# A change to a kernel

A Trainium2 kernel in Tile for eight cores. Each change is traced through the code before it is run; then its result is given, and at the end why.

## The inputs

From the reference program:

~~~python
kernel_name = 'mk_adaln_d1_jaxref_r4_ea2fef'
~~~

The reference program's inputs, by name, type and shape, before any split over the cores:

~~~text
L0_attn_x: bfloat16 [8, 512, 256]
L0_attn_ln_gamma: bfloat16 [256]
L0_attn_ln_beta: bfloat16 [256]
L0_attn_W_in: bfloat16 [1024, 256]
L0_attn_conv_w: bfloat16 [512, 1, 4]
L0_attn_conv_b: bfloat16 [512]
L0_attn_W_out: bfloat16 [256, 512]
L0_attn_A: bfloat16 [16, 16]
L0_attn_Bm: bfloat16 [16, 512]
L0_attn_Cm: bfloat16 [16, 512]
L0_ffn_w1: bfloat16 [8, 256, 1024]
L0_ffn_b1: bfloat16 [8, 1024]
L0_ffn_w2: bfloat16 [8, 1024, 256]
L0_ffn_b2: bfloat16 [8, 256]
L0_ffn_wr: bfloat16 [256, 8]
L0_ffn_br: bfloat16 [8]
L0_c: bfloat16 [8, 256]
L0_wmod: bfloat16 [256, 1536]
~~~

## The kernel

This version passes the check below. Parts that the changes do not touch are left out, as marked.

~~~python
import concourse.bass as bass
import concourse.tile as tile
from concourse import mybir
from concourse.libnrt import PhysicalAddress, get_dma_mask_from_physical, logical_to_physical_core_id
from concourse.kernels.custom_comms.operand import DstId, remote_transfer
BF = mybir.dt.bfloat16
FH = mybir.dt.float16
F32 = mybir.dt.float32
I32 = mybir.dt.int32
U32 = mybir.dt.uint32
ET = mybir.EngineType
OP = mybir.AluOpType
AF = mybir.ActivationFunctionType
AX = mybir.AxisListType
EPS = 1e-5
KEEP = set("""b1 erow x2 xh fin ident identh onesH iota_h pcol gsb mT c1T gT gb2 vals slot P gate pcol_i vec ot_0 ot_1""".split()) | {
    f"w{m}_{e}" for m in (1, 2) for e in range(8)}
CORES = ("core_a", "core_b", "hbm")
def input_shard_spec():
    return {
        "L0_attn_x": (CORES, None, None),
        "L0_c": (CORES, None),
    }
def kernel(tc, ins, outs):
    nc = tc.nc
    x_d, c_d, wmod_d = ins["L0_attn_x"], ins["L0_c"], ins["L0_wmod"]
# ... lines 27 to 29 left out
    with ExitStack() as ctx:
        cp = ctx.enter_context(tc.tile_pool(name="cp", bufs=1))
        every = cp.tile([128, 4, 8, 256], BF, name="every")
        actx = ExitStack()
        cur = {"p": cp}
        def T(name, shape, dt=F32):
            return (cp if name in KEEP else cur["p"]).tile(shape, dt, name=name)
        cur["p"] = actx.enter_context(tc.tile_pool(name="ap", bufs=1))
        wp = actx.enter_context(tc.tile_pool(name="wp", bufs=2))
        c_row = T("c_row", [1, 256], BF)
        nc.sync.dma_start(out=c_row[:], in_=c_d[:, :])
        x = T("x", [128, 4, 256], BF)
        nc.sync.dma_start(out=x[:], in_=x_d[0, :, :].rearrange("(j p) d -> p j d", p=128))
        wmod = T("wmod", [128, 2, 1536], BF)
        wmod_v = wmod_d[:, :].rearrange("(k p) n -> p k n", p=128)
        nc.sync.dma_start(out=wmod[:, :, 0:512], in_=wmod_v[:, :, 0:512])
        win = T("win", [128, 8, 256], BF)
# ... lines 47 to 49 left out
        bm = T("bm", [16, 512], BF)
        nc.sync.dma_start(out=bm[:], in_=ins["L0_attn_Bm"][:, :])
        nc.sync.dma_start(out=wmod[:, :, 512:1536], in_=wmod_v[:, :, 512:1536])
        wout = T("wout", [128, 2, 512], BF)
# ... lines 54 to 57 left out
        vrow = T("vrow", [20, 128], BF)
# ... lines 59 to 61 left out
        wr = T("wr", [128, 2, 8], BF)
        nc.sync.dma_start(out=wr[:], in_=ins["L0_ffn_wr"][:, :].rearrange("(k p) e -> p k e", p=128))
        cm = T("cm", [128, 512], BF)
        convb_h = T("convb_h", [128, 4], BF)
        nc.sync.dma_start(out=convb_h[:], in_=ins["L0_attn_conv_b"][:].rearrange("(p q) -> p q", p=128))
        br = T("br", [1, 8], BF)
# ... lines 68 to 74 left out
        onesb = T("onesb", [128, 128], BF)
        nc.vector.memset(onesb[:], 1.0)
        onesf = T("onesf", [128, 128])
# ... lines 78 to 80 left out
        ident = T("ident", [128, 128], BF)
# ... lines 82 to 84 left out
        sel = T("sel", [16, 128])
# ... lines 86 to 91 left out
        zbt = T("zbt", [128, 2, 240], BF)
        nc.gpsimd.memset(zbt[:, :, 0:112], 0.0)
        z2 = T("z2", [128, 240], BF)
# ... lines 95 to 102 left out
        nc.scalar.dma_start(out=cm[0:16, :], in_=ins["L0_attn_Cm"][:, :])
# ... lines 104 to 109 left out
        vec = T("vec", [128, 20])
        gam, bet = vec[:, 16:18], vec[:, 18:20]
        def rstd_of(var, name, between=()):
            between = list(between)
            def gap():
                if between:
                    between.pop(0)()
            n = var.shape[-1]
            ve, yi, t, r = T(name + "v", [128, n]), T(name + "i", [128, n], I32), T(name + "t", [128, n]), T(name, [128, n])
            nc.vector.tensor_scalar_add(ve[:], var, EPS)
            gap()
            nc.vector.tensor_scalar(out=yi[:], in0=ve[:].bitcast(I32), scalar1=-0.5, scalar2=1597463007.0, op0=OP.mult, op1=OP.add)
            y = yi[:].bitcast(F32)
            for _ in range(2):
                gap()
                nc.vector.tensor_mul(t[:], y, y)
                gap()
                nc.vector.scalar_tensor_tensor(out=t[:], in0=t[:], scalar=-0.5, in1=ve[:], op0=OP.mult, op1=OP.mult)
                gap()
                nc.vector.scalar_tensor_tensor(out=r[:], in0=t[:], scalar=1.5, in1=y, op0=OP.add, op1=OP.mult)
                y = r[:]
            while between:
                gap()
            return r
        def stats(dst, src):
            st = wp.tile([128, 6], F32, name="bnst", bufs=4)
            nc.vector.bn_stats(out=st[:], in_=src)
            return lambda: nc.vector.bn_aggr(out=dst, in_=st[:])
        def gatefix(out, g, name):
            sg, ab = T(name + "s", list(g.shape)), T(name + "a", list(g.shape))
            nc.vector.tensor_scalar(out=sg[:], in0=g, scalar1=0.0, scalar2=2.0, op0=OP.is_ge, op1=OP.mult)
            nc.vector.scalar_tensor_tensor(out=ab[:], in0=g, scalar=-1.0, in1=g, op0=OP.mult, op1=OP.max)
            nc.vector.tensor_scalar_max(ab[:], ab[:], 0.25)
            nc.vector.scalar_tensor_tensor(out=out, in0=sg[:], scalar=-1.0, in1=ab[:], op0=OP.add, op1=OP.mult)
        with tc.tile_pool(name="pa", bufs=1, space=bass.MemoryType.PSUM) as pa:
            def MM():
                return pa.tile([128, 512], F32, name="mm", bufs=8)
            def TR():
                return MM()[:].bitcast(BF)[:, 0:512]
            def SM():
                return MM()[:, 0:128]
            wps = MM()
            def spin(n, after=None):
                if after is not None:
                    nc.tensor.matmul(wps[0:4, 0:4], after, after, start=True, stop=True)
                for _ in range(n):
                    nc.tensor.matmul(wps[:], ident[:], ident[:].unsqueeze(1).broadcast_to([128, 4, 128]), start=True, stop=True)
            S = T("S", [128, 2, 128])
# ... lines 158 to 162 left out
            mrow, m8row, m64row = T("mrow", [16, 144]), T("m8row", [16, 128]), T("m64row", [16, 112])
            def power(k):
                ps = SM()
                nc.tensor.matmul(ps[0:16, 0:16], pw[k - 1][:, 16:32], pw[k - 1][:, 0:16], start=True, stop=True)
                nc.tensor.matmul(ps[0:16, 16:32], pw[k - 1][:, 0:16], pw[k - 1][:, 16:32], start=True, stop=True)
                nc.scalar.copy(pw[k][:], ps[0:16, 0:32])
            def modmm(o, c0, w):
                n = 0
                for s_ in (S_hi, S_lo):
                    for k in range(2):
                        nc.tensor.matmul(o, s_[:, k, :], wmod[:, k, c0:c0 + w], start=(n == 0), stop=(n == 3))
                        n += 1
            def row(r, k, have, take):
                ps = SM()
                nc.tensor.matmul(ps[0:16, 0:take * 16], pw[k][:, 0:16], r[:, 0:take * 16], start=True, stop=True)
                return lambda: nc.scalar.copy(r[:, have * 16:(have + take) * 16], ps[0:16, 0:take * 16])
            winT = T("winT", [128, 2, 8, 128], BF)
            def wint(hh, k):
                ps = TR()
                for q in range(4):
                    nc.tensor.transpose(ps[:, q * 128:(q + 1) * 128], win[:, hh * 4 + q, k * 128:(k + 1) * 128], ident[:])
                return lambda: nc.scalar.copy(winT[:, k, hh * 4:hh * 4 + 4, :].rearrange("p q n -> p (q n)"), ps[:])
# ... lines 185 to 187 left out
            convwf = T("convwf", [128, 16])
            def mkdiag(lo, hi):
                for i in range(lo, hi):
                    nc.gpsimd.tensor_scalar(out=diag[:, i, :], in0=ident[:], scalar1=convwf[:, i:i + 1], scalar2=None, op0=OP.mult)
# ... lines 192 to 217 left out
            rs1 = rstd_of(mv1[:, :, 1], "rs1", [lambda: None] * 5 + [lambda: nc.vector.tensor_scalar_add(ca1, psm[:, 256:512], 1.0)])
# ... lines 219 to 228 left out
            power(4)
            r2 = row(mrow, 2, 4, 4)
            w00()
            r2()
            nc.vector.tensor_scalar(out=u[:, 0, :], in0=x[:, 0, :], scalar1=mv1[:, 0, 0:1], scalar2=rs1[:, 0:1],
                                    op0=OP.subtract, op1=OP.mult)
            def norm1(j):
                nc.scalar.activation(u[:, j, :], x[:, j, :], AF.Identity, bias=nb1[:, j:j + 1], scale=rs1[:, j:j + 1])
            norm1(3)
            norm1(1)
            mkdiag(0, 5)
            nc.gpsimd.tensor_mul(h[:, 3, :], u[:, 3, :], ca1)
            nc.gpsimd.tensor_add(h[:, 3, :], h[:, 3, :], sa)
            mkdiag(5, 16)
# ... lines 243 to 246 left out
            norm1(2)
# ... lines 248 to 250 left out
            spin(1)
# ... lines 252 to 257 left out
            spin(1)
            def hmul(j):
                nc.vector.tensor_mul(h[:, j, :], u[:, j, :], ca1)
            def hadd(j):
                nc.vector.tensor_add(h[:, j, :], h[:, j, :], sa)
# ... lines 263 to 279 left out
            spin(1)
            bmT = T("bmT", [128, 4, 16], BF)
            psb = TR()
            for q in range(4):
                nc.tensor.transpose(psb[:, q * 16:(q + 1) * 16], bm[:, q:512:4], ident[0:16, 0:16])
            nc.scalar.copy(bmT[:].rearrange("p q s -> p (q s)"), psb[:, 0:64])
            power(8)
            ra = row(m64row, 7, 2, 2)
            ra()
            btl = T("btl", [16, 256])
            psb2 = MM()
            for q in range(4):
                nc.tensor.matmul(psb2[0:16, 0:256], bmT[:, q, :], win[:, q, :], start=(q == 0), stop=(q == 3))
            nc.scalar.copy(btl[:], psb2[0:16, 0:256])
            rb = row(m64row, 8, 4, 3)
            rb()
            psg = MM()
            modmm(psg[:, 0:256], 512, 256)
            ps2 = SM()
            nc.tensor.matmul(ps2[:, 0:128], sel[:], m8row[:], start=True, stop=True)
            nc.scalar.copy(z2[:, 112:240], ps2[:, 0:128])
            z3 = T("z3", [128, 112], BF)
            ps3 = SM()
            nc.tensor.matmul(ps3[:, 0:112], sel[:], m64row[:], start=True, stop=True)
            nc.scalar.copy(z3[:], ps3[:, 0:112])
            psv = TR()
            nc.tensor.transpose(psv[:, 0:20], vrow[0:20, :], ident[0:20, 0:20])
            nc.scalar.copy(vec[:], psv[:, 0:20])
            psT = SM()
            for c in range(12):
                for k in range(2):
                    nc.tensor.matmul(psT[:, c * 2:c * 2 + 2], wmod[:, k, c * 128:(c + 1) * 128], Sc[:, k, :], start=(k == 0), stop=(k == 1))
            for k in range(2):
                ps = SM()
                nc.tensor.matmul(ps[:, 0:128], btl[:, k * 128:(k + 1) * 128], mrow[:, 0:128], start=True, stop=True)
                nc.scalar.copy(zbt[:, k, 112:240], ps[:, 0:128])
# ... lines 316 to 326 left out
            for j in (1, 3):
                nc.scalar.activation(hn[:, j, :], h[:, j, :], AF.Identity, bias=nb2[:, j:j + 1], scale=rs2[:, j:j + 1])
            spin(8)
            psx = [TR(), TR()]
            for j in (0, 2, 1, 3):
                for k in range(2):
                    nc.tensor.transpose(psx[k][:, j * 128:(j + 1) * 128], hn[:, j, k * 128:(k + 1) * 128], ident[:])
                if j in (0, 2):
                    spin(1)
            spin(2)
            nc.vector.tensor_scalar(out=xnT[:, 0, :], in0=psx[0][:], scalar1=gam[:, 0:1], scalar2=bet[:, 0:1], op0=OP.mult, op1=OP.add)
            nc.scalar.activation(xnT[:, 1, :], psx[1][:], AF.Identity, bias=bet[:, 1:2], scale=gam[:, 1:2])
            def xproj(q):
                ps = MM()
                for k in range(2):
                    nc.tensor.matmul(ps[:], winT[:, k, q, :], xnT[:, k, :], start=(k == 0), stop=(k == 1))
                if q % 2:
                    nc.vector.tensor_copy(xp[:, q, 3:515], ps[:])
                else:
                    nc.scalar.copy(xp[:, q, 3:515], ps[:])
# ... lines 347 to 349 left out
            def zproj(q):
                psz = MM()
                for k in range(2):
                    nc.tensor.matmul(psz[:], winT[:, k, 4 + q, :], xnT[:, k, :], start=(k == 0), stop=(k == 1))
                nc.scalar.activation(tz[:, q, :], psz[:], AF.Tanh, scale=0.5)
            def conv(q):
                psc = MM()
                for tap in range(4):
                    nc.tensor.matmul(psc[:], diag[:, q * 4 + tap, :], xp[:, q, tap:tap + 512], start=(tap == 0), stop=(tap == 3))
                nc.scalar.activation(xc[:, q, :], psc[:], AF.Silu, bias=convb[:, q:q + 1])
            xproj(0)
            xproj(1)
# ... lines 362 to 372 left out
            s2 = T("s2", [128, 8], BF)
# ... lines 374 to 378 left out
            gaf = T("gaf", [128, 256])
# ... lines 380 to 397 left out
            zproj(0)
            conv(1)
            ps = MM()
# ... lines 401 to 419 left out
            mT = T("mT", [128, 12])
            nc.vector.reduce_sum(mT[:], psT[:, 0:24].rearrange("p (c v) -> p c v", v=2), axis=AX.X)
            conv(2)
            saT, sbT = mT[:, 0:2], mT[:, 6:8]
            c1T = T("c1T", [128, 2, 2])
            nc.vector.tensor_scalar_add(c1T[:], mT[:].rearrange("p (a b k) -> p a b k", a=2, b=3)[:, :, 1, :], 1.0)
            ca1T, cb1T = c1T[:, 0, :], c1T[:, 1, :]
            gT = T("gT", [128, 2, 2])
            gatefix(gT[:], mT[:].rearrange("p (a b k) -> p a b k", a=2, b=3)[:, :, 2, :], "gfc")
            gaT, gbT = gT[:, 0, :], gT[:, 1, :]
            woutT = T("woutT", [128, 4, 256], BF)
            def woutt(k):
                ps = TR()
                for q in range(4):
                    nc.tensor.transpose(ps[:, q * 128:(q + 1) * 128], wout[:, k, q:512:4], ident[:])
                nc.vector.tensor_tensor(out=woutT[:, :, k * 128:(k + 1) * 128], in0=ps[:].rearrange("p (q n) -> p q n", q=4),
                                        in1=gw[:, k * 128:(k + 1) * 128].unsqueeze(1).broadcast_to([128, 4, 128]), op=OP.mult)
            xT = T("xT", [128, 2, 512], BF)
            def xtr(k):
                ps = TR()
                for j in range(4):
                    nc.tensor.transpose(ps[:, j * 128:(j + 1) * 128], x[:, j, k * 128:(k + 1) * 128], ident[:])
                nc.scalar.copy(xT[:, k, :], ps[:])
            def bc8(v):
                return v.unsqueeze(2).broadcast_to([128, 2, 8])
            C = T("C", [128, 2, 32])
            wg, wg2 = T("wg", [128, 2, 8]), T("wg2", [128, 2, 8])
            rA, rG = T("rA", [128, 2, 2, 16], BF), T("rG", [128, 2, 2, 8], BF)
            brf = T("brf", [1, 8])
            kc = T("kc", [128, 4, 8])
            nc.vector.tensor_tensor(out=C[:, :, 0:8], in0=wr[:], in1=bc8(cb1T), op=OP.mult)
            nc.vector.tensor_tensor(out=C[:, :, 24:32], in0=wr[:], in1=bc8(sbT), op=OP.mult)
            nc.vector.tensor_tensor(out=wg[:], in0=C[:, :, 0:8], in1=bc8(gaT), op=OP.mult)
            nc.vector.tensor_copy(brf[:], br[:])
            woutt(0)
            nc.vector.tensor_tensor(out=C[:, :, 8:16], in0=wg[:], in1=bc8(ca1T), op=OP.mult)
            nc.vector.tensor_tensor(out=C[:, :, 16:24], in0=wg[:], in1=bc8(saT), op=OP.mult)
            nc.vector.tensor_scalar_mul(wg2[:], wg[:], 0.5)
            zproj(2)
            nc.vector.tensor_copy(rA[:, :, 0, :], C[:, :, 0:16])
            nc.vector.tensor_copy(rG[:, :, 0, :], wg2[:])
            nc.vector.tensor_sub(rA[:, :, 1, :], C[:, :, 0:16], rA[:, :, 0, :])
            nc.vector.tensor_sub(rG[:, :, 1, :], wg2[:], rG[:, :, 0, :])
            conv(3)
            xtr(0)
# ... lines 465 to 468 left out
            xtr(1)
# ... lines 470 to 482 left out
            def gate(q):
                psy = MM()
                nc.tensor.matmul(psy[:], ident[:], xc[:, q, :], start=True, stop=False)
                nc.tensor.matmul(psy[:], cm[:, q:512:4], state_f, start=False, stop=True)
                nc.vector.scalar_tensor_tensor(out=yT[:, q, :], in0=tz[:, q, :], scalar=1.0, in1=psy[:], op0=OP.add, op1=OP.mult)
# ... lines 488 to 490 left out
            psk = SM()
            for k in range(2):
                nc.tensor.matmul(psk[:, 0:32], onesf[:], C[:, k, :], start=(k == 0), stop=False)
            nc.tensor.matmul(psk[:, 24:32], onesf[0:1, :], brf[:], start=False, stop=True)
            nc.scalar.copy(kc[:].rearrange("p a e -> p (a e)"), psk[:, 0:32])
            csum, csp, cst, lb = [kc[:, i, :].unsqueeze(1).broadcast_to([128, 4, 8]) for i in range(4)]
            psw = SM()
            for q in range(4):
                for k in range(2):
                    nc.tensor.matmul(psw[:, q * 16:(q + 1) * 16], wout[:, k, q:512:4], rG[:, k].rearrange("p v e -> p (v e)"),
                                     start=(k == 0), stop=(k == 1))
            psX = SM()
            for j in range(4):
                for k in range(2):
                    nc.tensor.matmul(psX[:, j * 32:(j + 1) * 32], xT[:, k, j * 128:(j + 1) * 128], rA[:, k].rearrange("p v e -> p (v e)"),
                                     start=(k == 0), stop=(k == 1))
            gate(2)
            ww, wwb = T("ww", [128, 4, 8]), T("wwb", [128, 4, 2, 8], BF)
            XW = T("XW", [128, 4, 16])
            nc.vector.reduce_sum(ww[:], psw[:, 0:64].rearrange("p (q v e) -> p q e v", q=4, v=2), axis=AX.X)
            nc.vector.reduce_sum(XW[:], psX[:].rearrange("p (j v e) -> p j e v", j=4, v=2), axis=AX.X)
            nc.vector.tensor_copy(wwb[:, :, 0, :], ww[:])
            gate(3)
            nc.vector.tensor_sub(wwb[:, :, 1, :], ww[:], wwb[:, :, 0, :])
            nc.scalar.activation(warm[:], onesf[0:1, 0:8], AF.Gelu)
            def tok(v):
                return v.unsqueeze(2).broadcast_to([128, 4, 8])
# ... lines 518 to 520 left out
            def outp(j, q):
                nc.tensor.matmul(pxj[j], yT[:, q, j * 128:(j + 1) * 128], woutT[:, q, :], start=(q == 0 and j % 2 == 0), stop=False,
                                 skip_group_check=True)
                nc.tensor.matmul(psl[:, j * 16:(j + 1) * 16], yT[:, q, j * 128:(j + 1) * 128],
                                 wwb[:, q].rearrange("p v e -> p (v e)"), start=(q == 0 and j == 0), stop=(q == 3),
                                 skip_group_check=True)
# ... lines 527 to 541 left out
            for j in range(4):
# ... lines 543 to 551 left out
            spin(6, mv3[:].rearrange("p j v -> p (j v)")[:, 0:4])
# ... lines 553 to 558 left out
            spin(8, rs3[:])
# ... lines 560 to 572 left out
            spin(4, mx[:, 3, 0:4])
# ... lines 574 to 577 left out
            ixf = T("ixf", [128, 4])
            nc.vector.tensor_copy(ixf[:], ix[:, :, 0])
            oc = T("oc", [128, 4, 16], BF)
            i8b = iota8[:].unsqueeze(1).broadcast_to([128, 4, 8])
            ixb = ixf[:].unsqueeze(2).broadcast_to([128, 4, 8])
            nc.vector.tensor_tensor(out=oc[:, :, 0:8], in0=i8b, in1=ixb, op=OP.is_equal)
            nc.vector.tensor_tensor(out=oc[:, :, 8:16], in0=i8b, in1=ixb, op=OP.is_gt)
            psr = SM()
            for j in range(4):
                for i in range(j):
                    nc.tensor.matmul(psr[:, j * 8:(j + 1) * 8], onesb[:], oc[:, i, 0:8], start=(i == 0), stop=False)
                nc.tensor.matmul(psr[:, j * 8:(j + 1) * 8], before[:], oc[:, j, 0:8], start=(j == 0), stop=True)
            pst = SM()
# ... lines 591 to 593 left out
            tot = T("tot", [128, 16])
            nc.vector.tensor_copy(tot[:], pst[:, 0:16])
            vals = T("vals", [1, 16], I32)
            nc.vector.tensor_scalar_max(vals[:, 0:8], tot[0:1, 0:8], 1.0)
            sl3 = T("sl3", [128, 4, 8])
            nc.vector.tensor_tensor(out=sl3[:], in0=psr[:, 0:32].rearrange("p (j e) -> p j e", j=4),
                                    in1=tot[:, 8:16].unsqueeze(1).broadcast_to([128, 4, 8]), op=OP.add)
            nc.vector.tensor_copy(vals[:, 8:16], tot[0:1, 8:16])
            nc.vector.tensor_mul(sl3[:], sl3[:], oc[:, :, 0:8])
            slot = T("slot", [128, 4])
            pcol = T("pcol", [128, 4])
            nc.vector.tensor_copy(pcol[:], pcol_i[:])
            nc.vector.reduce_sum(slot[:], sl3[:], axis=AX.X)
            gb2 = T("gb2", [128, 8, 2])
            nc.vector.tensor_scalar_mul(gb2[:, :, 0], vec[:, 0:16:2], gbT[:, 0:1])
            P = T("P", [128, 4, 512], BF)
            for j in range(4):
                nc.vector.tensor_scalar(out=P[:, j, :], in0=iota_h[:], scalar1=slot[:, j:j + 1], scalar2=None, op0=OP.is_equal)
            nc.vector.tensor_scalar_mul(gb2[:, :, 1], vec[:, 1:16:2], gbT[:, 1:2])
# ... lines 613 to 616 left out
            nc.vector.tensor_scalar(out=gsb[:, 0, 0:512], in0=pg[0][:], scalar1=cb1T[:, 0:1], scalar2=sbT[:, 0:1],
# ... lines 618 to 620 left out
        cur["p"] = ctx.enter_context(tc.tile_pool(name="mp", bufs=1, reuse_waits="tile"))
        wp = ctx.enter_context(tc.tile_pool(name="wm", bufs=2, reuse_waits="tile"))
        why = "counts of 512 tokens computed on this core"
        _, vn = nc.values_load_multi_w_load_instructions(vals[0:1, 0:8], engines=[ET.PE, ET.Activation, ET.DVE], min_val=1, max_val=512,
                                                         skip_runtime_bounds_check_because=why)
        _, vb = nc.values_load_multi_w_load_instructions(vals[0:1, 8:16], engines=[ET.DVE], min_val=0, max_val=512,
                                                         skip_runtime_bounds_check_because=why)
        for e in range(8):
            nc.tensor.move_shape([nc.tensor.shape_register(e)], [[(1, vn[e]), (1, 1), (1, 1), (1, 1)]])
            nc.scalar.move_shape([nc.scalar.shape_register(e)], [[(1, vn[e]), (512, 2), (1, 1), (1, 1)]])
            nc.vector.move_shape([nc.vector.shape_register(e)], [[(1, vn[e]), (1, 1), (1, 1), (1, 1)]])
        OT = T("OT", [128, 2, 1024], BF)
        PT = T("PT", [128, 4, 512], BF)
        slr = T("slr", [128, 512], FH)
        with tc.tile_pool(name="pm", bufs=1, space=bass.MemoryType.PSUM) as pm:
            def W(dt=F32):
                return pm.tile([128, 2, 512], F32, name="w", bufs=3)
            def Q():
                return pm.tile([128, 512], F32, name="q", bufs=2)
            hms, ges = {}, {}
            def window(e):
                ges[e] = wp.tile([128, 2, 512], BF, name="ge", bufs=3)
                nc.vector.tensor_copy(ges[e][:], gsb[:, :, bass.ds(vb[e], 512)])
            def up(e):
                g = ges.pop(e)
                r = nc.tensor.shape_register(e)
                ra = nc.scalar.shape_register(e)
                hm = wp.tile([128, 8, 512], BF, name="hm", bufs=2)
                hms[e] = hm
                for i2 in range(4):
                    ph = W()
                    for u_ in range(2):
                        i = i2 * 2 + u_
                        nc.tensor.matmul(ph[:, u_, :].shape_from_register(r), b1[:, i * 128:(i + 1) * 128],
                                         erow[:, e, :].shape_from_register(r), start=True, stop=False)
                        for k in range(2):
                            nc.tensor.matmul(ph[:, u_, :].shape_from_register(r), W1[e][:, k, i * 128:(i + 1) * 128],
                                             g[:, k, :].shape_from_register(r), start=False, stop=(k == 1))
                    nc.scalar.activation(hm[:, i2 * 2:i2 * 2 + 2, :].shape_from_register(ra), ph[:].shape_from_register(ra), AF.Gelu)
# ... lines 660 to 673 left out
            window(0)
# ... lines 675 to 677 left out
            identh = T("identh", [128, 128], FH)
            onesH = T("onesH", [128, 128], FH)
            nc.vector.memset(onesH[:], 1.0)
            nc.vector.tensor_copy(identh[:], ident[:])
            pq = W()
            for j in range(4):
                ds_ = wp.tile([128, 128], FH, name="ds_", bufs=4)
# ... lines 685 to 696 left out
            O = T("O", [128, 4, 256], BF)
# ... lines 698 to 715 left out
                def route(src_logical, dst_logical):
                    node = arm.node_id_4 & 1
                    a = logical_to_physical_core_id(src_logical % 128, node, trn_type="TRN2")
                    b = logical_to_physical_core_id(dst_logical % 128, node, trn_type="TRN2")
                    return PhysicalAddress.from_phys(b), get_dma_mask_from_physical(a, b)
# ... lines 721 to 734 left out
~~~

## The check

Each version is built for the chip and then run in the instruction-level simulator with its race detector on. The run must end, and the outputs must be finite and agree with the reference within bounds. A version can fail by a data race, a semaphore race, a deadlock, NaN or inf, wrong values, a read of memory that it has not written, or a refusal by the build. The simulator fills memory that was never written with NaN and refuses most reads of bytes that still belong to an earlier tile. Tile gives a tile its slot at its first write; tiles of one tag take their slots in the order in which the code first writes them, while other ready work may be reordered; a deadlock over slots is found when the kernel is built.

## Change 1, to the kernel above

~~~diff
--- before.py
+++ after.py
@@ -37,7 +37,7 @@
         cur["p"] = actx.enter_context(tc.tile_pool(name="ap", bufs=1))
         wp = actx.enter_context(tc.tile_pool(name="wp", bufs=2))
         c_row = T("c_row", [1, 256], BF)
-        nc.sync.dma_start(out=c_row[:], in_=c_d[:, :])
+        nc.scalar.dma_start(out=c_row[:], in_=c_d[:, :])
         x = T("x", [128, 4, 256], BF)
         nc.sync.dma_start(out=x[:], in_=x_d[0, :, :].rearrange("(j p) d -> p j d", p=128))
         wmod = T("wmod", [128, 2, 1536], BF)
@@ -100,7 +100,7 @@
             nc.vector.memset(t_[:], 0.0)
         for t_ in (hcar, mrow_b, m8row_b):
             nc.vector.memset(t_[:], 0.0)
-        nc.scalar.dma_start(out=cm[0:16, :], in_=ins["L0_attn_Cm"][:, :])
+        nc.sync.dma_start(out=cm[0:16, :], in_=ins["L0_attn_Cm"][:, :])
         xnT = T("xnT", [128, 2, 512], BF)
         yT = T("yT", [128, 4, 512], BF)
         x2 = T("x2", [128, 4, 256])
@@ -226,36 +226,34 @@
             nc.scalar.copy(m8row[:, 16:32], pw[3][:, 16:32])
             nc.scalar.copy(sa, psm[:, 0:256])
             w00 = wint(0, 0)
+            for j in range(2):
+                nc.vector.tensor_scalar(out=u[:, j, :], in0=x[:, j, :], scalar1=mv1[:, j, 0:1], scalar2=rs1[:, j:j + 1],
+                                        op0=OP.subtract, op1=OP.mult)
+            def norm1(j):
+                nc.scalar.activation(u[:, j, :], x[:, j, :], AF.Identity, bias=nb1[:, j:j + 1], scale=rs1[:, j:j + 1])
+            norm1(3)
+            norm1(2)
             power(4)
             r2 = row(mrow, 2, 4, 4)
             w00()
             r2()
-            nc.vector.tensor_scalar(out=u[:, 0, :], in0=x[:, 0, :], scalar1=mv1[:, 0, 0:1], scalar2=rs1[:, 0:1],
-                                    op0=OP.subtract, op1=OP.mult)
-            def norm1(j):
-                nc.scalar.activation(u[:, j, :], x[:, j, :], AF.Identity, bias=nb1[:, j:j + 1], scale=rs1[:, j:j + 1])
-            norm1(3)
-            norm1(1)
-            mkdiag(0, 5)
+            mkdiag(0, 4)
             nc.gpsimd.tensor_mul(h[:, 3, :], u[:, 3, :], ca1)
             nc.gpsimd.tensor_add(h[:, 3, :], h[:, 3, :], sa)
-            mkdiag(5, 16)
+            mkdiag(4, 16)
             w01 = wint(0, 1)
             power(5)
             r3 = row(mrow, 3, 8, 1)
             r3()
-            norm1(2)
             w01()
             r8a = row(m8row, 4, 2, 2)
             r8a()
-            spin(1)
             w10 = wint(1, 0)
             power(6)
             nc.scalar.copy(m64row[:, 16:32], pw[6][:, 16:32])
             r8b = row(m8row, 5, 4, 4)
             w10()
             r8b()
-            spin(1)
             def hmul(j):
                 nc.vector.tensor_mul(h[:, j, :], u[:, j, :], ca1)
             def hadd(j):
@@ -277,42 +275,6 @@
             w11 = wint(1, 1)
             power(7)
             w11()
-            spin(1)
-            bmT = T("bmT", [128, 4, 16], BF)
-            psb = TR()
-            for q in range(4):
-                nc.tensor.transpose(psb[:, q * 16:(q + 1) * 16], bm[:, q:512:4], ident[0:16, 0:16])
-            nc.scalar.copy(bmT[:].rearrange("p q s -> p (q s)"), psb[:, 0:64])
-            power(8)
-            ra = row(m64row, 7, 2, 2)
-            ra()
-            btl = T("btl", [16, 256])
-            psb2 = MM()
-            for q in range(4):
-                nc.tensor.matmul(psb2[0:16, 0:256], bmT[:, q, :], win[:, q, :], start=(q == 0), stop=(q == 3))
-            nc.scalar.copy(btl[:], psb2[0:16, 0:256])
-            rb = row(m64row, 8, 4, 3)
-            rb()
-            psg = MM()
-            modmm(psg[:, 0:256], 512, 256)
-            ps2 = SM()
-            nc.tensor.matmul(ps2[:, 0:128], sel[:], m8row[:], start=True, stop=True)
-            nc.scalar.copy(z2[:, 112:240], ps2[:, 0:128])
-            z3 = T("z3", [128, 112], BF)
-            ps3 = SM()
-            nc.tensor.matmul(ps3[:, 0:112], sel[:], m64row[:], start=True, stop=True)
-            nc.scalar.copy(z3[:], ps3[:, 0:112])
-            psv = TR()
-            nc.tensor.transpose(psv[:, 0:20], vrow[0:20, :], ident[0:20, 0:20])
-            nc.scalar.copy(vec[:], psv[:, 0:20])
-            psT = SM()
-            for c in range(12):
-                for k in range(2):
-                    nc.tensor.matmul(psT[:, c * 2:c * 2 + 2], wmod[:, k, c * 128:(c + 1) * 128], Sc[:, k, :], start=(k == 0), stop=(k == 1))
-            for k in range(2):
-                ps = SM()
-                nc.tensor.matmul(ps[:, 0:128], btl[:, k * 128:(k + 1) * 128], mrow[:, 0:128], start=True, stop=True)
-                nc.scalar.copy(zbt[:, k, 112:240], ps[:, 0:128])
             rs2 = rstd_of(mv2[:, :, 1], "rs2", [
                 lambda: nc.vector.tensor_copy(mrow_b[0:16, :], mrow[:]),
                 lambda: None,
@@ -326,14 +288,43 @@
                                         op0=OP.subtract, op1=OP.mult)
             for j in (1, 3):
                 nc.scalar.activation(hn[:, j, :], h[:, j, :], AF.Identity, bias=nb2[:, j:j + 1], scale=rs2[:, j:j + 1])
-            spin(8)
+            psv = TR()
+            nc.tensor.transpose(psv[:, 0:20], vrow[0:20, :], ident[0:20, 0:20])
+            nc.scalar.copy(vec[:], psv[:, 0:20])
+            bmT = T("bmT", [128, 4, 16], BF)
+            psb = TR()
+            for q in range(4):
+                nc.tensor.transpose(psb[:, q * 16:(q + 1) * 16], bm[:, q:512:4], ident[0:16, 0:16])
+            nc.scalar.copy(bmT[:].rearrange("p q s -> p (q s)"), psb[:, 0:64])
+            power(8)
+            ra = row(m64row, 7, 2, 2)
+            ra()
+            rb = row(m64row, 8, 4, 3)
+            rb()
+            ps2 = SM()
+            nc.tensor.matmul(ps2[:, 0:128], sel[:], m8row[:], start=True, stop=True)
+            nc.scalar.copy(z2[:, 112:240], ps2[:, 0:128])
+            z3 = T("z3", [128, 112], BF)
+            ps3 = SM()
+            nc.tensor.matmul(ps3[:, 0:112], sel[:], m64row[:], start=True, stop=True)
+            nc.scalar.copy(z3[:], ps3[:, 0:112])
+            btl = T("btl", [16, 256])
+            psb2 = MM()
+            for q in range(4):
+                nc.tensor.matmul(psb2[0:16, 0:256], bmT[:, q, :], win[:, q, :], start=(q == 0), stop=(q == 3))
+            nc.scalar.copy(btl[:], psb2[0:16, 0:256])
             psx = [TR(), TR()]
             for j in (0, 2, 1, 3):
                 for k in range(2):
                     nc.tensor.transpose(psx[k][:, j * 128:(j + 1) * 128], hn[:, j, k * 128:(k + 1) * 128], ident[:])
-                if j in (0, 2):
-                    spin(1)
+                if j == 1:
+                    spin(2)
             spin(2)
+            zc = []
+            for k in range(2):
+                ps = SM()
+                nc.tensor.matmul(ps[:, 0:128], btl[:, k * 128:(k + 1) * 128], mrow[:, 0:128], start=True, stop=True)
+                zc.append(ps)
             nc.vector.tensor_scalar(out=xnT[:, 0, :], in0=psx[0][:], scalar1=gam[:, 0:1], scalar2=bet[:, 0:1], op0=OP.mult, op1=OP.add)
             nc.scalar.activation(xnT[:, 1, :], psx[1][:], AF.Identity, bias=bet[:, 1:2], scale=gam[:, 1:2])
             def xproj(q):
@@ -357,6 +348,8 @@
                 for tap in range(4):
                     nc.tensor.matmul(psc[:], diag[:, q * 4 + tap, :], xp[:, q, tap:tap + 512], start=(tap == 0), stop=(tap == 3))
                 nc.scalar.activation(xc[:, q, :], psc[:], AF.Silu, bias=convb[:, q:q + 1])
+            for k in range(2):
+                nc.scalar.copy(zbt[:, k, 112:240], zc[k][:, 0:128])
             xproj(0)
             xproj(1)
             nc.vector.tensor_copy(convb[:], convb_h[:])
@@ -370,12 +363,18 @@
                     n += 1
             nc.vector.tensor_copy(s1[:], ps[:, 0:64])
             xproj(2)
+            psg = MM()
+            modmm(psg[:, 0:256], 512, 256)
             s2 = T("s2", [128, 8], BF)
             ps = SM()
             for i in range(8):
                 nc.tensor.matmul(ps[:, 0:8], z2[:, (7 - i) * 16:(7 - i) * 16 + 128], s1[:, i:64:8], start=(i == 0), stop=(i == 7))
             nc.vector.tensor_copy(s2[:], ps[:, 0:8])
             xproj(3)
+            psT = SM()
+            for c in range(12):
+                for k in range(2):
+                    nc.tensor.matmul(psT[:, c * 2:c * 2 + 2], wmod[:, k, c * 128:(c + 1) * 128], Sc[:, k, :], start=(k == 0), stop=(k == 1))
             gaf = T("gaf", [128, 256])
             gw = T("gw", [128, 256])
             nc.scalar.copy(ga, psg[:, 0:256])
@@ -395,8 +394,43 @@
                 nc.tensor.matmul(ps[0:16, jc * 8:(jc + 1) * 8], m8row_b[:, jc * 16:(jc + 1) * 16], c3[:], start=False, stop=True,
                                  skip_group_check=True)
             nc.vector.tensor_copy(hcar[0:16].rearrange("p c j -> p j c"), ps[0:16, 0:64].rearrange("p (j c) -> p j c", j=8))
+            mT = T("mT", [128, 12])
+            nc.vector.reduce_sum(mT[:], psT[:, 0:24].rearrange("p (c v) -> p c v", v=2), axis=AX.X)
+            saT, sbT = mT[:, 0:2], mT[:, 6:8]
+            c1T = T("c1T", [128, 2, 2])
+            nc.vector.tensor_scalar_add(c1T[:], mT[:].rearrange("p (a b k) -> p a b k", a=2, b=3)[:, :, 1, :], 1.0)
+            ca1T, cb1T = c1T[:, 0, :], c1T[:, 1, :]
+            gT = T("gT", [128, 2, 2])
+            gatefix(gT[:], mT[:].rearrange("p (a b k) -> p a b k", a=2, b=3)[:, :, 2, :], "gfc")
+            gaT, gbT = gT[:, 0, :], gT[:, 1, :]
             zproj(0)
+            xT = T("xT", [128, 2, 512], BF)
+            def xtr(k):
+                ps = TR()
+                for j in range(4):
+                    nc.tensor.transpose(ps[:, j * 128:(j + 1) * 128], x[:, j, k * 128:(k + 1) * 128], ident[:])
+                nc.scalar.copy(xT[:, k, :], ps[:])
+            xtr(0)
+            def bc8(v):
+                return v.unsqueeze(2).broadcast_to([128, 2, 8])
+            C = T("C", [128, 2, 32])
+            wg, wg2 = T("wg", [128, 2, 8]), T("wg2", [128, 2, 8])
+            rA, rG = T("rA", [128, 2, 2, 16], BF), T("rG", [128, 2, 2, 8], BF)
+            brf = T("brf", [1, 8])
+            kc = T("kc", [128, 4, 8])
+            nc.vector.tensor_tensor(out=C[:, :, 0:8], in0=wr[:], in1=bc8(cb1T), op=OP.mult)
+            nc.vector.tensor_tensor(out=C[:, :, 24:32], in0=wr[:], in1=bc8(sbT), op=OP.mult)
+            nc.vector.tensor_tensor(out=wg[:], in0=C[:, :, 0:8], in1=bc8(gaT), op=OP.mult)
+            nc.vector.tensor_copy(brf[:], br[:])
+            nc.vector.tensor_tensor(out=C[:, :, 8:16], in0=wg[:], in1=bc8(ca1T), op=OP.mult)
+            nc.vector.tensor_tensor(out=C[:, :, 16:24], in0=wg[:], in1=bc8(saT), op=OP.mult)
+            nc.vector.tensor_scalar_mul(wg2[:], wg[:], 0.5)
+            nc.vector.tensor_copy(rA[:, :, 0, :], C[:, :, 0:16])
+            nc.vector.tensor_copy(rG[:, :, 0, :], wg2[:])
+            nc.vector.tensor_sub(rA[:, :, 1, :], C[:, :, 0:16], rA[:, :, 0, :])
+            nc.vector.tensor_sub(rG[:, :, 1, :], wg2[:], rG[:, :, 0, :])
             conv(1)
+            xtr(1)
             ps = MM()
             for j in range(8):
                 nc.tensor.matmul(ps[0:16, j * 64:(j + 1) * 64], ident[:, j * 16:(j + 1) * 16], s1[:], start=(j == 0), stop=False,
@@ -417,16 +451,29 @@
                 nc.gpsimd.tensor_mul(xga[:, j, :], h[:, j, :], gaf[:])
                 nc.gpsimd.tensor_add(xga[:, j, :], xga[:, j, :], x[:, j, :])
             zproj(1)
-            mT = T("mT", [128, 12])
-            nc.vector.reduce_sum(mT[:], psT[:, 0:24].rearrange("p (c v) -> p c v", v=2), axis=AX.X)
+            psk = SM()
+            for k in range(2):
+                nc.tensor.matmul(psk[:, 0:32], onesf[:], C[:, k, :], start=(k == 0), stop=False)
+            nc.tensor.matmul(psk[:, 24:32], onesf[0:1, :], brf[:], start=False, stop=True)
+            nc.scalar.copy(kc[:].rearrange("p a e -> p (a e)"), psk[:, 0:32])
+            csum, csp, cst, lb = [kc[:, i, :].unsqueeze(1).broadcast_to([128, 4, 8]) for i in range(4)]
+            psw = SM()
+            for q in range(4):
+                for k in range(2):
+                    nc.tensor.matmul(psw[:, q * 16:(q + 1) * 16], wout[:, k, q:512:4], rG[:, k].rearrange("p v e -> p (v e)"),
+                                     start=(k == 0), stop=(k == 1))
+            psX = SM()
+            for j in range(4):
+                for k in range(2):
+                    nc.tensor.matmul(psX[:, j * 32:(j + 1) * 32], xT[:, k, j * 128:(j + 1) * 128], rA[:, k].rearrange("p v e -> p (v e)"),
+                                     start=(k == 0), stop=(k == 1))
+            ww, wwb = T("ww", [128, 4, 8]), T("wwb", [128, 4, 2, 8], BF)
+            XW = T("XW", [128, 4, 16])
+            nc.vector.reduce_sum(ww[:], psw[:, 0:64].rearrange("p (q v e) -> p q e v", q=4, v=2), axis=AX.X)
+            nc.vector.reduce_sum(XW[:], psX[:].rearrange("p (j v e) -> p j e v", j=4, v=2), axis=AX.X)
+            nc.vector.tensor_copy(wwb[:, :, 0, :], ww[:])
+            nc.vector.tensor_sub(wwb[:, :, 1, :], ww[:], wwb[:, :, 0, :])
             conv(2)
-            saT, sbT = mT[:, 0:2], mT[:, 6:8]
-            c1T = T("c1T", [128, 2, 2])
-            nc.vector.tensor_scalar_add(c1T[:], mT[:].rearrange("p (a b k) -> p a b k", a=2, b=3)[:, :, 1, :], 1.0)
-            ca1T, cb1T = c1T[:, 0, :], c1T[:, 1, :]
-            gT = T("gT", [128, 2, 2])
-            gatefix(gT[:], mT[:].rearrange("p (a b k) -> p a b k", a=2, b=3)[:, :, 2, :], "gfc")
-            gaT, gbT = gT[:, 0, :], gT[:, 1, :]
             woutT = T("woutT", [128, 4, 256], BF)
             def woutt(k):
                 ps = TR()
@@ -434,39 +481,13 @@
                     nc.tensor.transpose(ps[:, q * 128:(q + 1) * 128], wout[:, k, q:512:4], ident[:])
                 nc.vector.tensor_tensor(out=woutT[:, :, k * 128:(k + 1) * 128], in0=ps[:].rearrange("p (q n) -> p q n", q=4),
                                         in1=gw[:, k * 128:(k + 1) * 128].unsqueeze(1).broadcast_to([128, 4, 128]), op=OP.mult)
-            xT = T("xT", [128, 2, 512], BF)
-            def xtr(k):
-                ps = TR()
-                for j in range(4):
-                    nc.tensor.transpose(ps[:, j * 128:(j + 1) * 128], x[:, j, k * 128:(k + 1) * 128], ident[:])
-                nc.scalar.copy(xT[:, k, :], ps[:])
-            def bc8(v):
-                return v.unsqueeze(2).broadcast_to([128, 2, 8])
-            C = T("C", [128, 2, 32])
-            wg, wg2 = T("wg", [128, 2, 8]), T("wg2", [128, 2, 8])
-            rA, rG = T("rA", [128, 2, 2, 16], BF), T("rG", [128, 2, 2, 8], BF)
-            brf = T("brf", [1, 8])
-            kc = T("kc", [128, 4, 8])
-            nc.vector.tensor_tensor(out=C[:, :, 0:8], in0=wr[:], in1=bc8(cb1T), op=OP.mult)
-            nc.vector.tensor_tensor(out=C[:, :, 24:32], in0=wr[:], in1=bc8(sbT), op=OP.mult)
-            nc.vector.tensor_tensor(out=wg[:], in0=C[:, :, 0:8], in1=bc8(gaT), op=OP.mult)
-            nc.vector.tensor_copy(brf[:], br[:])
             woutt(0)
-            nc.vector.tensor_tensor(out=C[:, :, 8:16], in0=wg[:], in1=bc8(ca1T), op=OP.mult)
-            nc.vector.tensor_tensor(out=C[:, :, 16:24], in0=wg[:], in1=bc8(saT), op=OP.mult)
-            nc.vector.tensor_scalar_mul(wg2[:], wg[:], 0.5)
             zproj(2)
-            nc.vector.tensor_copy(rA[:, :, 0, :], C[:, :, 0:16])
-            nc.vector.tensor_copy(rG[:, :, 0, :], wg2[:])
-            nc.vector.tensor_sub(rA[:, :, 1, :], C[:, :, 0:16], rA[:, :, 0, :])
-            nc.vector.tensor_sub(rG[:, :, 1, :], wg2[:], rG[:, :, 0, :])
             conv(3)
-            xtr(0)
             for j in range(4):
                 nc.scalar.copy(xga_b[:, 0, j, :], xga[:, j, :])
                 nc.gpsimd.tensor_sub(xga_b[:, 1, j, :], xga[:, j, :], xga_b[:, 0, j, :])
             zproj(3)
-            xtr(1)
             before = T("before", [128, 128], BF)
             nc.gpsimd.affine_select(out=before[:], in_=onesb[:], pattern=[[1, 128]], compare_op=OP.is_gt,
                                     fill=0.0, base=0, channel_multiplier=-1)
@@ -488,30 +509,8 @@
             gate(0)
             woutt(1)
             gate(1)
-            psk = SM()
-            for k in range(2):
-                nc.tensor.matmul(psk[:, 0:32], onesf[:], C[:, k, :], start=(k == 0), stop=False)
-            nc.tensor.matmul(psk[:, 24:32], onesf[0:1, :], brf[:], start=False, stop=True)
-            nc.scalar.copy(kc[:].rearrange("p a e -> p (a e)"), psk[:, 0:32])
-            csum, csp, cst, lb = [kc[:, i, :].unsqueeze(1).broadcast_to([128, 4, 8]) for i in range(4)]
-            psw = SM()
-            for q in range(4):
-                for k in range(2):
-                    nc.tensor.matmul(psw[:, q * 16:(q + 1) * 16], wout[:, k, q:512:4], rG[:, k].rearrange("p v e -> p (v e)"),
-                                     start=(k == 0), stop=(k == 1))
-            psX = SM()
-            for j in range(4):
-                for k in range(2):
-                    nc.tensor.matmul(psX[:, j * 32:(j + 1) * 32], xT[:, k, j * 128:(j + 1) * 128], rA[:, k].rearrange("p v e -> p (v e)"),
-                                     start=(k == 0), stop=(k == 1))
             gate(2)
-            ww, wwb = T("ww", [128, 4, 8]), T("wwb", [128, 4, 2, 8], BF)
-            XW = T("XW", [128, 4, 16])
-            nc.vector.reduce_sum(ww[:], psw[:, 0:64].rearrange("p (q v e) -> p q e v", q=4, v=2), axis=AX.X)
-            nc.vector.reduce_sum(XW[:], psX[:].rearrange("p (j v e) -> p j e v", j=4, v=2), axis=AX.X)
-            nc.vector.tensor_copy(wwb[:, :, 0, :], ww[:])
             gate(3)
-            nc.vector.tensor_sub(wwb[:, :, 1, :], ww[:], wwb[:, :, 0, :])
             nc.scalar.activation(warm[:], onesf[0:1, 0:8], AF.Gelu)
             def tok(v):
                 return v.unsqueeze(2).broadcast_to([128, 4, 8])
@@ -539,6 +538,15 @@
             nc.vector.tensor_copy(iota8[:], iota_i[:, 0:8])
             nc.vector.tensor_add(LA[:], LA[:], Lt[:])
             nc.vector.tensor_copy(iota_h[:], iota_i[:])
+            pcol = T("pcol", [128, 4])
+            nc.vector.tensor_copy(pcol[:], pcol_i[:])
+            gb2 = T("gb2", [128, 8, 2])
+            for dt_ in range(2):
+                nc.vector.tensor_scalar_mul(gb2[:, :, dt_], vec[:, dt_:16:2], gbT[:, dt_:dt_ + 1])
+            identh = T("identh", [128, 128], FH)
+            onesH = T("onesH", [128, 128], FH)
+            nc.vector.memset(onesH[:], 1.0)
+            nc.vector.tensor_copy(identh[:], ident[:])
             for j in range(4):
                 outp(j, 3)
             spin(4)
@@ -549,14 +557,14 @@
                 f()
             lg = T("lg", [128, 4, 8])
             Lm = T("Lm", [128, 4, 8])
-            spin(6, mv3[:].rearrange("p j v -> p (j v)")[:, 0:4])
+            spin(4, mv3[:].rearrange("p j v -> p (j v)")[:, 0:4])
             rs3 = rstd_of(mv3[:, :, 1], "rs3", [
                 lambda: nc.vector.tensor_add(LA[:], LA[:], Lt[:]),
                 lambda: nc.vector.tensor_tensor(out=Lm[:], in0=csum, in1=tok(mv3[:, :, 0]), op=OP.mult),
                 lambda: None,
                 lambda: nc.vector.tensor_sub(LA[:], LA[:], Lm[:]),
             ])
-            spin(8, rs3[:])
+            spin(4, rs3[:])
             nb3 = T("nb3", [128, 4])
             nc.vector.tensor_tensor(out=LA[:], in0=LA[:], in1=tok(rs3[:]), op=OP.mult)
             nc.vector.scalar_tensor_tensor(out=nb3[:], in0=mv3[:, :, 0], scalar=-1.0, in1=rs3[:], op0=OP.mult, op1=OP.mult)
@@ -570,65 +578,57 @@
                 nc.vector.max(mx[:, j, :], lg[:, j, :])
             for j in range(4):
                 nc.vector.max_index(ix[:, j, :], mx[:, j, :], lg[:, j, :])
-            spin(4, mx[:, 3, 0:4])
             gate_ = T("gate", [128, 4])
             nc.gpsimd.tensor_sub(gate_[:], mx[:, :, 0], mx[:, :, 1])
             nc.scalar.activation(gate_[:], gate_[:], AF.Tanh, scale=0.5)
             nc.gpsimd.tensor_scalar(out=gate_[:], in0=gate_[:], scalar1=0.5, scalar2=0.5, op0=OP.mult, op1=OP.add)
-            ixf = T("ixf", [128, 4])
-            nc.vector.tensor_copy(ixf[:], ix[:, :, 0])
             oc = T("oc", [128, 4, 16], BF)
             i8b = iota8[:].unsqueeze(1).broadcast_to([128, 4, 8])
-            ixb = ixf[:].unsqueeze(2).broadcast_to([128, 4, 8])
+            ixb = ix[:, :, 0].unsqueeze(2).broadcast_to([128, 4, 8])
             nc.vector.tensor_tensor(out=oc[:, :, 0:8], in0=i8b, in1=ixb, op=OP.is_equal)
             nc.vector.tensor_tensor(out=oc[:, :, 8:16], in0=i8b, in1=ixb, op=OP.is_gt)
-            psr = SM()
+            psr, pst = SM(), SM()
+            for i in range(4):
+                nc.tensor.matmul(psr[:, 0:32], onesb[:], oc[:, i, 8:16].unsqueeze(1).broadcast_to([128, 4, 8]), start=(i == 0), stop=False,
+                                 skip_group_check=True)
             for j in range(4):
                 for i in range(j):
-                    nc.tensor.matmul(psr[:, j * 8:(j + 1) * 8], onesb[:], oc[:, i, 0:8], start=(i == 0), stop=False)
-                nc.tensor.matmul(psr[:, j * 8:(j + 1) * 8], before[:], oc[:, j, 0:8], start=(j == 0), stop=True)
-            pst = SM()
+                    nc.tensor.matmul(psr[:, j * 8:(j + 1) * 8], onesb[:], oc[:, i, 0:8], start=False, stop=False, skip_group_check=True)
+                nc.tensor.matmul(psr[:, j * 8:(j + 1) * 8], before[:], oc[:, j, 0:8], start=False, stop=True, skip_group_check=True)
             for j in range(4):
                 nc.tensor.matmul(pst[:, 0:16], onesb[:], oc[:, j, :], start=(j == 0), stop=(j == 3))
             spin(4)
-            tot = T("tot", [128, 16])
-            nc.vector.tensor_copy(tot[:], pst[:, 0:16])
+            sl3 = T("sl3", [128, 4, 8])
+            nc.vector.tensor_mul(sl3[:], oc[:, :, 0:8], psr[:, 0:32].rearrange("p (j e) -> p j e", j=4))
+            slot = T("slot", [128, 4])
             vals = T("vals", [1, 16], I32)
-            nc.vector.tensor_scalar_max(vals[:, 0:8], tot[0:1, 0:8], 1.0)
-            sl3 = T("sl3", [128, 4, 8])
-            nc.vector.tensor_tensor(out=sl3[:], in0=psr[:, 0:32].rearrange("p (j e) -> p j e", j=4),
-                                    in1=tot[:, 8:16].unsqueeze(1).broadcast_to([128, 4, 8]), op=OP.add)
-            nc.vector.tensor_copy(vals[:, 8:16], tot[0:1, 8:16])
-            nc.vector.tensor_mul(sl3[:], sl3[:], oc[:, :, 0:8])
-            slot = T("slot", [128, 4])
-            pcol = T("pcol", [128, 4])
-            nc.vector.tensor_copy(pcol[:], pcol_i[:])
+            nc.vector.tensor_scalar_max(vals[:, 0:8], pst[0:1, 0:8], 1.0)
             nc.vector.reduce_sum(slot[:], sl3[:], axis=AX.X)
-            gb2 = T("gb2", [128, 8, 2])
-            nc.vector.tensor_scalar_mul(gb2[:, :, 0], vec[:, 0:16:2], gbT[:, 0:1])
+            nc.vector.tensor_copy(vals[:, 8:16], pst[0:1, 8:16])
             P = T("P", [128, 4, 512], BF)
             for j in range(4):
                 nc.vector.tensor_scalar(out=P[:, j, :], in0=iota_h[:], scalar1=slot[:, j:j + 1], scalar2=None, op0=OP.is_equal)
-            nc.vector.tensor_scalar_mul(gb2[:, :, 1], vec[:, 1:16:2], gbT[:, 1:2])
+            why = "counts of 512 tokens computed on this core"
+            def counts(eng, *shape):
+                _, v = nc.values_load_multi_w_load_instructions(vals[0:1, 0:8], engines=[eng.engine], min_val=1, max_val=512,
+                                                                skip_runtime_bounds_check_because=why)
+                for e in range(8):
+                    eng.move_shape([eng.shape_register(e)], [[(1, v[e]), *shape]])
+            _, vb = nc.values_load_multi_w_load_instructions(vals[0:1, 8:16], engines=[ET.DVE], min_val=0, max_val=512,
+                                                             skip_runtime_bounds_check_because=why)
+            counts(nc.vector, (1, 1), (1, 1), (1, 1))
+            counts(nc.scalar, (512, 2), (1, 1), (1, 1))
             pg = [MM(), MM()]
             for j in range(4):
                 for k in range(2):
                     nc.tensor.matmul(pg[k][:], xh[:, j, k * 128:(k + 1) * 128], P[:, j, :], start=(j == 0), stop=(j == 3))
+            counts(nc.tensor, (1, 1), (1, 1), (1, 1))
             nc.vector.tensor_scalar(out=gsb[:, 0, 0:512], in0=pg[0][:], scalar1=cb1T[:, 0:1], scalar2=sbT[:, 0:1],
                                     op0=OP.mult, op1=OP.add)
             nc.scalar.activation(gsb[:, 1, 0:512], pg[1][:], AF.Identity, bias=sbT[:, 1:2], scale=cb1T[:, 1:2])
         actx.close()
         cur["p"] = ctx.enter_context(tc.tile_pool(name="mp", bufs=1, reuse_waits="tile"))
         wp = ctx.enter_context(tc.tile_pool(name="wm", bufs=2, reuse_waits="tile"))
-        why = "counts of 512 tokens computed on this core"
-        _, vn = nc.values_load_multi_w_load_instructions(vals[0:1, 0:8], engines=[ET.PE, ET.Activation, ET.DVE], min_val=1, max_val=512,
-                                                         skip_runtime_bounds_check_because=why)
-        _, vb = nc.values_load_multi_w_load_instructions(vals[0:1, 8:16], engines=[ET.DVE], min_val=0, max_val=512,
-                                                         skip_runtime_bounds_check_because=why)
-        for e in range(8):
-            nc.tensor.move_shape([nc.tensor.shape_register(e)], [[(1, vn[e]), (1, 1), (1, 1), (1, 1)]])
-            nc.scalar.move_shape([nc.scalar.shape_register(e)], [[(1, vn[e]), (512, 2), (1, 1), (1, 1)]])
-            nc.vector.move_shape([nc.vector.shape_register(e)], [[(1, vn[e]), (1, 1), (1, 1), (1, 1)]])
         OT = T("OT", [128, 2, 1024], BF)
         PT = T("PT", [128, 4, 512], BF)
         slr = T("slr", [128, 512], FH)
@@ -671,14 +671,10 @@
                     nc.vector.tensor_scalar(out=ot[:, dt_, :].shape_from_register(rv), in0=po[dt_][:].shape_from_register(rv),
                                             scalar1=gbT[:, dt_:dt_ + 1], scalar2=gb2[:, e, dt_:dt_ + 1], op0=OP.mult, op1=OP.add)
                 nc.vector.tensor_copy(OT[:, :, bass.ds(vb[e], 512)], ot[:])
-            window(0)
+            ges[0] = gsb
             window(1)
             up(0)
             window(2)
-            identh = T("identh", [128, 128], FH)
-            onesH = T("onesH", [128, 128], FH)
-            nc.vector.memset(onesH[:], 1.0)
-            nc.vector.tensor_copy(identh[:], ident[:])
             pq = W()
             for j in range(4):
                 ds_ = wp.tile([128, 128], FH, name="ds_", bufs=4)
~~~

### Trace

1. The diff, in order.
- `c_row` load moves to the scalar queue, `cm[0:16]` load to sync.
- u[:,0..1] go to VectorE and u[:,2..3] to ScalarE, ahead of `power(4)`; `mkdiag` splits at 4; spins go.
- The block bmT…zbt leaves its place: vec, bmT, power(8), m64row, z2, z3 and btl come after `hn`; the zbt matmuls come after psx as `zc`; psg follows `xproj(2)`, psT follows `xproj(3)` (tag "mm", 8 banks).
- mT, C, rA, rG, xT, psk, psw, psX, ww and wwb move earlier.
- pcol, gb2, identh and onesH move earlier.
- `ixf` and `tot` vanish; psr gains a 32-column group; vals reads pst.
- Register loads become `counts(eng, …)`, before and after the pg matmuls.
- `ges[0] = gsb` replaces `window(0)`.

2. Loads. Does c_row or cm lose an ordering? Each DMA still writes the same tile, and Tile derives the waits from tile accesses. HWDGE serves both SP and ACT. Neither load casts or transposes in a new way. Closed by the unchanged operands.

3. norm1. `nb1[:, j:j + 1]` is now read before `power(4)`. Where is nb1 written? In the old code norm1(3) ran after `power(4)`, row, `w00()`, `r2()` and the u[:,0] op, all printed, none writing nb1. The write is therefore before `w00 = wint(0, 0)`. u[:,1] on VectorE computes (x-mean)*rs1 with mv1[:, 1, 0:1] and rs1[:, 1:2]: the same value. j=0,1 and 3,2 cover all four. `mkdiag(0,4)` and `mkdiag(4,16)` cover 0..15.

4. Powers. power(8) reads pw[7], written by `power(7)` before `w11()`. `ra` uses pw[7] on m64row[:,0:32]; columns 16:32 came from pw[6] earlier. It writes 32:64. `rb` uses pw[8] with take 3, reads 0:48, writes 64:112. ps3 reads 112 columns: all written. m8row is finished by r8b (64:128) before ps2. mrow is finished by r3 (128:144) before `mrow_b` is copied.

5. vec. gam and bet are slices of vec, written now after hn but before `xnT[:, 0, :]`. Could an rs2 lambda in the omitted lines read vec, z2 or z3? The remaining lambdas are left out; nothing printed shows such a read. The printed readers, xnT, s2 and gb2, come later.

6. zbt. The zc copies precede `xproj(0)` and hence the s1 matmuls. Is btl written first? `nc.scalar.copy(btl[:], psb2[0:16, 0:256])` precedes them in the text. zc lives in its own two banks, so no open group shares a bank with it.

7. Slots of "mm". Does something hold eight? Around zc the live tiles are wps, psx[0], psx[1], zc[0], zc[1]: 5. xproj(0) makes 6 with all readers of the older ones earlier in the text. After xproj(2): wps, psg and the s2 bank, with xproj banks draining. psg ends at `nc.scalar.copy(ga, …)`; psT ends at the reduce before zproj(0). xtr, psk, psw and psX each have their reader in text before gate(0). Compared with before, psk, psw and psX are no longer live alongside gate's banks. Each requester can be served by earlier work, so no cycle forms.

8. Early tiles. gatefix, C, wg and rA read mT and wr: mT comes before C. `xtr(0)` reads x and ident, both old. psX needs xT[:,0] and xT[:,1]: xtr(1) follows conv(1), psX follows zproj(1). psw reads rG, both halves written. psk accumulates over columns 0:32 with start at k=0, then 24:32 with start=False: the bits there are set, so it adds. psw restarts per q in one bank; `first_mm` clears the bits of the whole bank (the Trainium skill, PSUM page), but each q finishes k=0 and k=1 before the next, so no sum is lost.

9. psr. First trip: i=0, start=True, writes 32 columns as [4,8], the broadcast operand carrying the same element count, as spin does with [128,4,128]. i=1..3 add. Then j=0: before @ oc[0] adds to 0:8. j=3: three ones matmuls and one `before` add to 24:32. No further start, so no bit is cleared. Result: offset plus rank, which is the old tot[8:16] + psr. Counts up to 512 are exact in fp32. `tensor_mul(sl3, oc, psr)` has one PSUM input, legal by the PSUM page. `vals` takes pst[0:1], one PSUM input, int32 output in SBUF.

10. ix. `ixb` is now the index tile itself with stride 8 elements. The Vector engine page says integer operands are converted, exact below 2^24; indices are 0..7, so the compares equal the old ones. ix's declaration is left out.

11. counts. For vector, scalar and tensor the loop writes shape_register(0..7) with the old tuples: (512,2) only for scalar. vals is in KEEP and fully written (0:8, 8:16) before the first load. `vn` disappears: its printed readers were only the move_shape lines; the printed down code uses a register. A reader in lines left out cannot be judged.

12. gsb. vb[0] counts tokens with `iota8 > index` at iota 0: always 0. Thus window(0) copied gsb[:,:,0:512], and g[:, k, :] now starts at gsb's row k, column 0: the same data. gsb's width is left out, but ds(vb,512) with vb up to 512 implies 1024. Does the wider slice alter the matmul? `shape_from_register(r)` supplies (1, vn), so at most 512 elements are read, all written by the two gsb ops for pg[0] and pg[1]. Whether the builder also compares the static 1024 with 512 is not shown; it remains the main doubt. gsb is in KEEP, so actx.close() does not free it.

13. identh, onesH, pcol and gb2 are in KEEP, hence pool cp both before and after. gb2 loops dt_=0,1 with vec[:, dt_:16:2], the same columns, after vec and gbT. Their later readers are unchanged, and ixf and tot, no longer made, only free room.

14. Weighing. No printed line breaks a value, an order or a slot. The riskiest access is g[:, k, :] on gsb, closed by `.shape_from_register(r)` and vb[0]=0; a builder refusal over the wide slice or the unsigned index would come next. The forecast is a pass.

Verdict before the run: it passes the check (chance of passing: 77 in 100).

### Result

The version was refused by the build.

~~~text
AssertionError: matmul output free dimension mismatch: expected 1024 (rhs free dimension), but got 512
~~~

## Trying a fix

Steps 12 and 14 left this open as the main doubt. `g[:, k, :]` on `gsb`, put in by `ges[0] = gsb`, has the likely width 1024 that the message expects from the rhs; `ph[:, u_, :]` is the output of 512. The repair has to hand `up(0)` a view 512 columns wide, still without the copy.

~~~diff
--- before.py
+++ after.py
@@ -672,5 +672,5 @@
                                             scalar1=gbT[:, dt_:dt_ + 1], scalar2=gb2[:, e, dt_:dt_ + 1], op0=OP.mult, op1=OP.add)
                 nc.vector.tensor_copy(OT[:, :, bass.ds(vb[e], 512)], ot[:])
-            ges[0] = gsb
+            ges[0] = gsb[:, :, 0:512]
             window(1)
             up(0)
~~~

`up(0)` slices the view again as `g[:, k, :]`, which gives 512 columns of gsb row k, the width of `ph[:, u_, :]` and of a window tile. Both halves of columns 0:512 are written before `actx.close()`, and vb[0] is 0. No tile or slot is added. The risks are that a view does not take a second slice and a later fault that the build had not reached, such as the unsigned `ix` operand or the register loads. Chance of passing: 84 in 100.

The patched version passed the check.

The run confirms that a view of `gsb` 512 columns wide satisfies the build, that `g[:, k, :]` can slice the view again, and that `up(0)` then gives right values; the patched version was not run on a chip. The patch cures the fault for the check, adds no order and gives up nothing of the change, since the copy of `window(0)` stays out. The width of `gsb` rests on a left-out line, as "likely" says.

## Why change 1 failed

The builder compares the declared free sizes of the moving operand and the output; the count in the shape register, at most 512, does not enter that comparison. The rule is read from the message.

Before the change `window(0)` protected this matmul: it copied 512 columns into a `ge` tile of `[128, 2, 512]`, which `up(0)` then sliced.

On a chip. The build refuses this version, so no program exists and nothing reaches a chip.

The trace in hindsight. Step 12 reached the line and both numbers, and asked whether the builder compares them. It then left that as "the main doubt", resting on `.shape_from_register(r)` supplying `vn` of at most 512. That bounds what is read at run time; that it also stands in for the declared shape at build time was assumed, unchecked.

The printed code pointed the other way: `window` built `ge` at exactly 512, equal to the last dimension of `W()`. The width of the other moving operand in `up`, `erow[:, e, :]`, is not printed.

Step 14 then named this access as closed by `.shape_from_register(r)` and `vb[0]=0`. The second settles only the values, the first only the run-time count; neither settles the operand's shape. Its other worry, the unsigned index, is answered: the patched version keeps `ixb` as the change wrote it and passes.

To carry over. When a copied, exactly sized tile is replaced by its larger source as a matmul's moving operand, compare the declared free sizes of operand and output. A count from a shape register did not satisfy the builder's check here.
